# A change to a kernel

A Trainium2 kernel in raw Bass. Each change is traced through the code before it is run; then its result is given, and at the end why.

## The inputs

From the reference program:

~~~python
kernel_name = 'mk_adaln_d1_jaxref_r8_fc0b66'
~~~

The reference program's inputs, by name, type and shape:

~~~text
L0_attn_x: float32 [8, 1024, 128]
L0_attn_ln1_w: float32 [128]
L0_attn_ln1_b: float32 [128]
L0_attn_q_w: float32 [64, 128]
L0_attn_q_b: float32 [64]
L0_attn_k_w: float32 [64, 128]
L0_attn_k_b: float32 [64]
L0_attn_v_w: float32 [128, 128]
L0_attn_v_b: float32 [128]
L0_attn_o_w: float32 [128, 128]
L0_attn_o_b: float32 [128]
L0_attn_ln2_w: float32 [128]
L0_attn_ln2_b: float32 [128]
L0_attn_f1_w: float32 [512, 128]
L0_attn_f1_b: float32 [512]
L0_attn_f2_w: float32 [128, 512]
L0_attn_f2_b: float32 [128]
L0_ffn_gate_w: float32 [16, 128]
L0_ffn_gate_bias: float32 [16]
L0_ffn_w1: float32 [16, 64, 128]
L0_ffn_w2: float32 [16, 128, 64]
L0_ffn_w3: float32 [16, 64, 128]
L0_ffn_ws1: float32 [64, 128]
L0_ffn_ws2: float32 [128, 64]
L0_ffn_ws3: float32 [64, 128]
L0_c: float32 [8, 128]
L0_wmod: float32 [128, 768]
~~~

## The kernel

This version passes the check below. Parts that the changes do not touch are left out, as marked.

~~~python
from contextlib import ExitStack
import concourse.bass as bass
from concourse import mybir
F32 = mybir.dt.float32
F32R = mybir.dt.float32r
BF16 = mybir.dt.bfloat16
ALU = mybir.AluOpType
ACT = mybir.ActivationFunctionType
AX = mybir.AxisListType
P = 128
D = 128
F = 64
NSEQ = 8
STEPS = 8
TILES = 4
W = TILES * P
E = 16
NG = 4
UNITS = 8
ALLU = UNITS + 1
FC = 4
LN_EPS = 1e-5
ATTN_EPS = 1e-6
MASKED = -1e30
SENTINEL = -2e30
CHOSEN = 2e30
MLP_SLOT = 6
GA, SB, CB, GB = range(4)
ROW_SA, ROW_CA, ROW_GA = range(3)
def layer_kernel(nc, a):
    x_v = a["x"].rearrange("(q s t p) d -> q s p t d", q=2, s=STEPS, t=TILES)
    out_v = a["out"].rearrange("(q s t p) d -> q s p t d", q=2, s=STEPS, t=TILES)
    with ExitStack() as ctx:
        def sb(name, shape, dt=F32):
            return ctx.enter_context(nc.sbuf_tensor(name, shape, dt))
        def ps(name, shape):
            return ctx.enter_context(nc.psum_tensor(name, shape, F32))
        def sem(name):
            return ctx.enter_context(nc.semaphore(name))
# ... lines 40 to 55 left out
        modr = sb("modr", [P, 3, NSEQ, D])
# ... lines 57 to 100 left out
        X = sb("X", [P, 2, TILES, D])
# ... lines 102 to 138 left out
        GLO_POOL = (3, 5)
        def wait_glo(eng, s, i):
            mine = [k for k in range(2 * FC) if (k in GLO_POOL) == (i in GLO_POOL)]
            eng.wait_ge(g_lo_pool if i in GLO_POOL else g_lo_dve, len(mine) * s + mine.index(i) + 1)
        def yT_of(q):
            return psY[:, :] if q else psP[:, 1, :]
        scores, nums, kv = psP[:, :, 0:P], psR[:, :, 0:D + 1], psR[:, 0, D + 4:2 * D + 5]
        small_in, attn_in, moe_in = sem("small_in"), sem("attn_in"), sem("moe_in")
        s_silu, s_cb, s_modr_ps, s_modr_cp, s_modc_ps, s_setup = (
            sem(n) for n in ("c_silu", "c_spread", "modr_ps", "modr_copied", "modc_ps", "setup_step"))
        s_fold_ps, s_wvo, s_vb_ps, s_modr, s_weights, s_pool0 = (
            sem(n) for n in ("fold_ps", "wvo_ready", "vbias_ps", "modr_ready", "weights_ready", "pool_consts"))
        xa_in = [sem("xa_in0"), sem("xa_in1")]
# ... lines 152 to 165 left out
        S = {n: sem(n) for n in names}
# ... lines 167 to 172 left out
        ROUTE = 13
        def iterations(eng, iteration):
            iteration(None, 0, 1, 2)
            with eng.Fori(1, STEPS - 2) as t:
                iteration(t - 1, t, t + 1, t + 2)
            iteration(STEPS - 3, STEPS - 2, STEPS - 1, None)
            iteration(STEPS - 2, STEPS - 1, None, None)
            iteration(STEPS - 1, None, None, None)
        wait_value = {e.engine: e.alloc_register("wait_value") for e in (nc.sync, nc.tensor, nc.vector)}
        def stand_alone(eng, semaphore, value):
            if not isinstance(value, int):
                eng.reg_mov(wait_value[eng.engine], value)
                value = wait_value[eng.engine]
            eng.wait_ge(small_in, 16 * len(SMALL))
            eng.wait_ge(semaphore, value)
        def seq(s, q):
            return s // 2 + NSEQ // 2 * q
        def wide(row, n=TILES):
            return row.unsqueeze(1).to_broadcast([P, n, row.shape[-1]])
        raw_w1, raw_w3, raw_w2 = X, Xo, h2T
        raw_f1, raw_f2 = g, gu
        raw_sh = hid
        raw_qk = y
        raw_v = o
        wmod = xg
        raw_vw, raw_owT = o[:, 0, 0, :], o[:, 0, 1, :]
        wvo = o[:, 0, 2, :]
        ln1b_sp, vb_sp = o[:, 1, 0, :], o[:, 1, 1, :]
        LN1W, LN1B, LN2W, LN2B, QB, KB, VB, F2B = range(8)
        cspread = x1
        flat = lambda t3: t3[:, :, :, :].rearrange("p a b c -> p (a b c)")
        SMALL = [(cT[:, :], "cT"), (flat(wmod)[:, 0:6 * D], "wmod"), (vecs[:, :], "vecs"), (f1b[:, :], "f1b")]
        ATTN = [(raw_vw, "v_w"), (raw_owT, "o_wT"), (raw_qk[:, :], "qk_wT"), (ident[:, :], "ident"),
                (causal[:, :], "causal"), (carry[:, :], "carry"), (raw_f1[:, 0, :], "f1_wT"),
                (ob_row[:, :], "o_b_row"), (gb_row[:, :], "gate_b_row")]
        MOE = [(flat(raw_w1), "w1T"), (flat(raw_w3), "w3T"), (raw_w2[:, :, :].rearrange("p a b -> p (a b)"), "w2T"),
# ... lines 209 to 214 left out
            def rows_of(view, q, s):
                return view[q, bass.ds(s, 1), :, :, :].rearrange("o p t d -> (o p) t d")
            def load_x(dst, loaded, s):
                for q in range(2):
                    sp.dma_start(dst[:, q, :, :], rows_of(x_v, q, s)).then_inc(loaded[q], 16)
            def get(places, done):
                for dst, name in places:
                    sp.dma_start(dst, a[name]).then_inc(done, 16)
# ... lines 223 to 241 left out
                    sp.wait_ge(X_ready, 2 * s + 2)
                    sp.dma_start(Xo[:, :, :, :], X[:, :, :, :]).then_inc(Xo_ready, 16)
                if c is not None:
                    for q in range(2):
                        stand_alone(sp, stored[q], 16 * c + 16)
            iterations(sp, iteration)
        @block.tensor
        def _(pe):
            def product(out, w_h, w_l, x_h, x_l, start=True, stop=True):
                pe.matmul(out, w_h, x_h, start=start, stop=False)
                pe.matmul(out, w_l, x_h, start=False, stop=False)
                return pe.matmul(out, w_h, x_l, start=False, stop=stop)
            pe.wait_ge(small_in, 16 * len(SMALL))
            pe.wait_ge(s_cb, 1)
            wm = flat(wmod)
            for b in range(NSEQ):
                pe.matmul(banks[b][:, 0:3 * D], cspread[:, b // TILES, b % TILES, :], wm[:, 0:3 * D],
                          start=True, stop=True).then_inc(s_modr_ps, 1)
            pe.wait_ge(s_modr_cp, NSEQ)
            for j in range(4):
                last = pe.matmul(psA[:, j * NSEQ:(j + 1) * NSEQ], wm[:, (2 + j) * D:(3 + j) * D], silu_c[:, :],
                                 start=True, stop=True)
            last.then_inc(s_modc_ps, 1)
            pe.wait_ge(attn_in, 16 * len(ATTN))
            pe.matmul(psB[:, 0:D], raw_vw, raw_owT, start=True, stop=True)
            for k in range(2):
                for q in range(2):
                    pe.matmul(psC[:, k:k + 1], raw_qk[:, (2 * k + q) * P:(2 * k + q + 1) * P], vecs[:, LN1B:LN1B + 1],
                              start=(q == 0), stop=(q == 1))
            for c in range(FC):
                last = pe.matmul(psY[:, c:c + 1], raw_f1[:, 0, c * P:(c + 1) * P], vecs[:, LN2B:LN2B + 1],
# ... lines 273 to 277 left out
            def transposes(bank, src, done):
                for t in range(TILES):
                    last = pe.transpose(bank[:, t * P:(t + 1) * P], src[:, t, :], ident[:, :])
                last.then_inc(done, 1)
            def p_transpose(p, q):
                pe.wait_ge(u1_ready, 2 * p + q + 1)
                if q == 0 and not (isinstance(p, int) and p == 0):
                    pe.wait_ge(sc_ready, TILES * p)
                transposes(psP[:, q, :], u1[:, q, :, :], u1T_ps)
            def p_v(p, q):
                pe.wait_ge(u1hi, 2 * p + q + 1)
                pe.wait_ge(u1lo, 2 * p + q + 1)
                for t in range(TILES):
                    cols = slice(t * P, (t + 1) * P)
                    last = product(psP[:, q, cols], u1T_h[:, q, cols], u1T_l[:, q, cols], wv_h[:, :], wv_l[:, :])
                last.then_inc(v_ps, 1)
            def p_qk(p, k):
                pe.wait_ge(v_ready, 2 * p + k + 1)
                for q in range(2):
                    last = product(psP[:, k, :], wqk_h[:, 2 * k + q, :], wqk_l[:, 2 * k + q, :],
                                   u1T_h[:, q, :], u1T_l[:, q, :], start=(q == 0), stop=(q == 1))
                last.then_inc(k_ps if k else q_ps, 1)
            def p_kt(p):
                pe.wait_ge(q_relu, p + 1)
                pe.wait_ge(kT_ready, p + 1)
                for t in range(TILES):
                    last = pe.transpose(psP[:, 0, t * P:(t + 1) * P], kT[:, t * P:(t + 1) * P], ident[:, :])
                last.then_inc(kt_ps, 1)
            def a_scores(c, s, t):
                if t == 0:
                    pe.wait_ge(qT_ready, s + 1)
                    pe.wait_ge(kT_ready, s + 1)
                    pe.wait_ge(kt_ready, s + 1)
                    pe.wait_ge(k_relu, s + 1)
                    if c is not None:
                        pe.wait_ge(out_ready, 2 * c + 1)
                else:
                    pe.wait_ge(sc_ready, TILES * s + t)
                cols = slice(t * P, (t + 1) * P)
                for q in range(2):
                    rows = slice(F * q, F * q + F)
                    last = pe.matmul(scores[:, q, :], kT[rows, cols], qT[rows, cols], start=True, stop=True)
                last.then_inc(sc_ps, 1)
            def a_sums(s, t):
                if t == 0:
                    pe.wait_ge(v_ready, 2 * s + 2)
                    pe.wait_ge(state_ready, s + 1)
                    if not (isinstance(s, int) and s == 0):
                        pe.wait_ge(tanh_done, s)
                        pe.wait_ge(combT_ready, s)
                else:
                    pe.wait_ge(x1_ready, TILES * s + t)
                for q in range(2):
                    rows = slice(F * q, F * q + F)
                    pe.matmul(kv[rows, :], kt[:, t, rows], v1[:, q, t, :], start=True, stop=True)
                pe.wait_ge(sc_ready, TILES * s + t + 1)
                if t:
                    pe.wait_ge(state_sum, TILES * s + t)
                cols = slice(t * P, (t + 1) * P)
                for q in range(2):
                    rows = slice(F * q, F * q + F)
                    pe.matmul(nums[:, q, :], scT[:, t % 2, q, :], v1[:, q, t, :], start=True, stop=False)
                    last = pe.matmul(nums[:, q, :], qT[rows, cols], state[rows, :], start=False, stop=True)
                last.then_inc(num_ps, 1)
            def a_transpose2(s, q):
                pe.wait_ge(u2b_ready if q else u2_ready, s + 1)
                transposes(psR[:, q, :], un[:, q, :, :], u2T_ps)
            def a_f1(c, s, i):
                q, j = i // FC, i % FC
                if j == 0:
                    pe.wait_ge(u2hi_dve if q else u2hi, s + 1)
                    pe.wait_ge(u2lo, 2 * s + q + 1)
                if c is not None and i == 0:
# ... lines 351 to 357 left out
            def a_f2(s, i):
                q, j = i // FC, i % FC
                pe.wait_ge(g_hi, 2 * FC * s + i + 1)
                wait_glo(pe, s, i)
                product(psR[:, q, :], f2_h[:, j, :], f2_l[:, j, :], ghi[:, i % 3, :], glo[:, i % 3, :],
                        start=(j == 0), stop=(j == FC - 1)).then_inc(f2_ps, 1)
            def a_y2T(s, q):
                pe.wait_ge(y2_ready, 2 * s + q + 1)
                for t in range(TILES):
                    last = pe.transpose(psR[:, q, t * P:(t + 1) * P], y2[:, q, t * P:(t + 1) * P], ident[:, :])
                last.then_inc(y2T_ps, 1)
            def a_transpose3(s, q):
                pe.wait_ge(u3b_ready if q else u3_ready, s + 1)
                transposes(psR[:, q, :], un[:, q, :, :], u3T_ps)
            def a_gate(s):
                pe.wait_ge(h2_ready, 2 * s + 2)
                for k in range(8):
                    last = pe.matmul(psR[:, 0, k * E:(k + 1) * E], h2T[:, k // TILES, (k % TILES) * P:(k % TILES + 1) * P],
                                     gate_w[:, :], start=True, stop=True)
                last.then_inc(gate_ps, 1)
            def a_parts(s):
                stand_alone(pe, parts_ready, s + 1)
                wb = psR[:, 1, :].bitcast(BF16)
                for k in range(8):
                    last = pe.transpose(wb[0:3 * E, k * P:(k + 1) * P], parts[:, k, :], ident_b[:, :])
                last.then_inc(parts_ps, 1)
            def c_up(c, n, s):
                q, uu = n // ALLU, n % ALLU
                if uu == 0:
                    pe.wait_ge(h2hi, 2 * c + q + 1)
                    pe.wait_ge(h2lo, 2 * c + q + 1)
                if uu == UNITS:
                    pe.wait_ge(hid_ready, 2 * ALLU * c + n)
                    product(psC[:, :], w1_h[:, uu, :], w1_l[:, uu, :], h2_h[:, q, :], h2_l[:, q, :]).then_inc(w1_ps, 1)
                    return
                first = isinstance(c, int) and c == 0 and n == 0
                if first:
                    pe.wait_ge(gelu_done, 2 * FC)
                else:
                    pe.wait_ge(silu_done, 2 * ALLU * c + n - (uu == 0))
                if n == MLP_SLOT and s is not None:
                    pe.wait_ge(gelu_done, 2 * FC * s + 2 * FC - 1)
                product(psA[:, :], w1_h[:, uu, :], w1_l[:, uu, :], h2_h[:, q, :], h2_l[:, q, :]).then_inc(w1_ps, 1)
                if not first:
                    pe.wait_ge(gu_ready, 2 * UNITS * c + UNITS * q + uu)
                if n == MLP_SLOT and s is not None:
                    pe.wait_ge(gelu_done, 2 * FC * s + 2 * FC)
                product(psB[:, :], w3_h[:, uu, :], w3_l[:, uu, :], h2_h[:, q, :], h2_l[:, q, :]).then_inc(w3_ps, 1)
            def c_comb(c, n):
                q, uu = n // ALLU, n % ALLU
                if uu == UNITS:
                    return
                if n == 0:
                    pe.wait_ge(combT_ready, c + 1)
                if n:
                    pe.wait_ge(hid_ready, 2 * ALLU * c + n)
                pe.matmul(psC[:, :], sel[:, uu, :], combT[:, q * W:(q + 1) * W], start=True, stop=True).then_inc(comb_ps, 1)
            def c_down(c, n, s):
                q, uu = n // ALLU, n % ALLU
                pe.wait_ge(hid_hi, 2 * ALLU * c + n + 1)
                pe.wait_ge(hid_lo, 2 * ALLU * c + n + 1)
                if n == ALLU:
                    pe.wait_ge(y_ready, 2 * c + 1)
                if n == 0 and s is None:
                    pe.wait_ge(out_ready, 2 * c)
                rows = slice(0, P) if uu < UNITS else slice(F, P)
                product(psY[:, :], w2_h[rows, uu, :], w2_l[rows, uu, :], hid_h[rows, n % 3, :], hid_l[rows, n % 3, :],
                        start=(uu == 0), stop=(uu == UNITS)).then_inc(w2_ps, 1)
            def c_yT(c, q):
                pe.wait_ge(y_ready, 2 * c + q + 1)
                if q == 0:
                    pe.wait_ge(k_relu, min(c + 3, STEPS) if isinstance(c, int) else c + 3)
                for t in range(TILES):
                    last = pe.transpose(yT_of(q)[:, t * P:(t + 1) * P], y[:, t * P:(t + 1) * P], ident[:, :])
                last.then_inc(yT_ps, 1)
# ... lines 433 to 441 left out
            a_scores(None, 0, 1)
            a_sums(0, 0)
            def iteration(c, s, p, m):
                for n in range(2 * ALLU + 2):
# ... lines 446 to 448 left out
                        if c is None:
                            pe.wait_ge(s_weights, 2)
                            pe.wait_ge(moe_in, 16 * len(MOE))
                        for i in range(2 * FC + 2):
                            if i < 2 * FC:
                                a_f1(c, s, i)
                            if c is not None and i == 1:
                                c_down(c, n - 2, s)
                            if c is not None and i == 2 * FC:
                                c_up(c, n, s)
                                c_comb(c, n)
                            if i >= 2:
                                a_f2(s, i - 2)
                    if s is not None and n == 18:
                        c_up(s, 0, None)
                    if p is not None and n == 17:
                        p_kt(p)
                    if c is not None and shared:
                        c_down(c, n - 2, s)
                    if c is not None and 1 <= n < 2 * ALLU and not mlp:
                        c_up(c, n, s)
                    if s is not None and 1 <= n < TILES - 1:
                        a_scores(None, s, n + 1)
                    if p is not None and n == 3:
                        p_transpose(p, 0)
                        p_transpose(p, 1)
                    if s is not None and n == 7:
                        a_y2T(s, 0)
                        a_y2T(s, 1)
                    if c is not None and 1 <= n < 2 * ALLU and not mlp:
                        c_comb(c, n)
                    if s is not None and n == 11:
                        a_transpose3(s, 0)
                        a_transpose3(s, 1)
                    if s is not None and n == 12:
                        a_gate(s)
                    if p is not None and n == 5:
                        p_qk(p, 0)
                    if s is not None and n == 5:
                        a_transpose2(s, 0)
                        a_transpose2(s, 1)
                    if p is not None and n == 5:
                        p_qk(p, 1)
                    if p is not None and n == 2 * ALLU + 1:
                        a_scores(None, p, 1)
                    if c is not None and n >= 2 and not shared and not mlp:
                        c_down(c, n - 2, s)
                    if s is not None and 1 <= n < TILES:
                        a_sums(s, n)
                    if p is not None and n == 4:
                        p_v(p, 0)
                        p_v(p, 1)
                    if c is not None and n == 12:
                        c_yT(c, 0)
                    if p is not None and n == 18:
                        a_scores(c, p, 0)
                    if s is not None and n == 18:
                        a_parts(s)
                if s is not None:
                    c_comb(s, 0)
                if p is not None:
                    a_sums(p, 0)
                if c is not None:
                    c_yT(c, 1)
            iterations(pe, iteration)
        @block.scalar
        def _(act):
            act.wait_ge(small_in, 16 * len(SMALL))
            act.activation(silu_c[:, :], cT[:, :], ACT.Silu).then_inc(s_silu, 1)
            def normalise(dst, src, name, q):
                for t in range(TILES):
                    k = q * TILES + t
                    last = act.activation(dst[:, q, t, :], src[:, q, t, :], ACT.Identity, scale=rstd[name][:, k:k + 1],
                                          bias=shift[name][:, k:k + 1])
                return last
            def m_norm(m, q):
                act.wait_ge(shift_done["x"], m + 1)
                normalise(u, xa, "x", q).then_inc(u_ready, 1)
            def p_norm(p, q):
                act.wait_ge(shift_done["h"], p + 1)
                if not (isinstance(p, int) and p == 0):
                    act.wait_ge(kT_ready, p)
                normalise(u1, h, "h", q).then_inc(u1_ready, 1)
            def p_u1hi(p, q):
                act.wait_ge(u1T_ps, 2 * p + q + 1)
                act.activation(u1T_h[:, q, :], psP[:, q, :], ACT.Copy).then_inc(u1hi, 1)
            def p_exp(p, k):
                act.wait_ge(k_ps if k else q_ps, p + 1)
                act.activation((eQ, eK)[k].rearrange("p t d -> p (t d)"), psP[:, k, :], ACT.Exp, bias=bq[:, k:k + 1])
            def p_relu(p, k):
                if k == 0 and not (isinstance(p, int) and p == 0):
                    act.wait_ge(num_ps, TILES * p)
                act.activation((qT, kT)[k][:, :], psP[:, k, :], ACT.Relu, bias=bq[:, k:k + 1]).then_inc(k_relu if k else q_relu, 1)
            def p_kt(p):
                act.wait_ge(kt_ps, p + 1)
                act.activation(kt[:, :, :].rearrange("p t d -> p (t d)"), psP[:, 0, :], ACT.Copy).then_inc(kt_ready, 1)
            def a_norm2(s):
                act.wait_ge(shift_done["x1"], s + 1)
                normalise(un, x1, "x1", 1).then_inc(u2b_ready, 1)
            def a_norm3(s):
                act.wait_ge(shift_done["X"], s + 1)
                normalise(un, X, "X", 1).then_inc(u3b_ready, 1)
            def a_u2hi(s):
                act.wait_ge(u2T_ps, 2 * s + 1)
                act.activation(u2T_h[:, 0, :], psR[:, 0, :], ACT.Copy).then_inc(u2hi, 1)
            def a_gelu(s, i):
                act.wait_ge(f1_ps, 2 * FC * s + i + 1)
                if i >= 2:
                    act.wait_ge(g_hi, 2 * FC * s + i - 1)
                    wait_glo(act, s, i - 2)
                act.activation(gf[:, i % 2, :], (psA, psB)[i % 2][:, :], ACT.Gelu,
                               bias=f1bias[:, i % FC:i % FC + 1]).then_inc(gelu_done, 1)
            def a_y2(s, q):
                act.wait_ge(f2_ps, 2 * FC * s + FC * q + FC)
                b = seq(s, q)
                act.activation(y2[:, q, :], psR[:, q, :], ACT.Identity, scale=modc[:, GA, bass.ds(b, 1)],
                               bias=gaf2b[:, bass.ds(b, 1)]).then_inc(y2_ready, 1)
            def a_h2(s, q):
                act.wait_ge(u3T_ps, 2 * s + q + 1)
                b = seq(s, q)
                act.activation(h2T[:, q, :], psR[:, q, :], ACT.Identity, scale=modc[:, CB, bass.ds(b, 1)],
                               bias=modc[:, SB, bass.ds(b, 1)]).then_inc(h2_ready, 1)
            def a_tanh(s):
                act.wait_ge(gate_ps, s + 1)
                act.activation(th[:, :, :].rearrange("p k e -> p (k e)"), psR[:, 0, 0:8 * E], ACT.Tanh,
                               scale=0.5).then_inc(tanh_done, 1)
            def a_combT(s):
                act.wait_ge(parts_ps, s + 1)
                act.activation(combT[:, :], psR[0:3 * E, 1, :].bitcast(BF16), ACT.Copy).then_inc(combT_ready, 1)
            def c_silu(c, n):
                uu = n % ALLU
                act.wait_ge(w1_ps, 2 * ALLU * c + n + 1)
                if uu < UNITS:
                    act.activation(g[:, n % 2, :], psA[:, :], ACT.Silu).then_inc(silu_done, 1)
                else:
                    act.activation(g[F:P, n % 2, :], psC[0:F, :], ACT.Silu).then_inc(silu_done, 1)
            def c_hi(c, n):
                act.wait_ge(hid_ready, 2 * ALLU * c + n + 1)
                rows = slice(0, P) if n % ALLU < UNITS else slice(F, P)
                act.activation(hid_h[rows, n % 3, :], hid[rows, n % 3, :], ACT.Copy).then_inc(hid_hi, 1)
            def c_y(c, q):
                act.wait_ge(w2_ps, 2 * ALLU * c + ALLU * q + ALLU)
                act.activation(y[:, :], psY[:, :], ACT.Copy,
                               scale=modc[:, GB, bass.ds(seq(c, q), 1)]).then_inc(y_ready, 1)
# ... lines 593 to 605 left out
            def iteration(c, s, p, m):
                for n in range(2 * ALLU + 2):
                    if n == MLP_SLOT and s is not None:
# ... lines 609 to 618 left out
                        a_y2(s, 1)
                    else:
                        if c is not None and n == ALLU + 2:
                            c_y(c, 0)
# ... lines 623 to 644 left out
                        p_exp(p, 1)
                    if p is not None and n == 7:
                        p_relu(p, 0)
                        p_relu(p, 1)
                    if m is not None and n == 8:
                        m_norm(m, 0)
                    if m is not None and n == 9:
                        m_norm(m, 1)
                    if s is not None and n == 10:
                        a_norm3(s)
                    if s is not None and n == 11:
                        a_h2(s, 0)
                        a_h2(s, 1)
                    if s is not None and n == 12:
                        a_tanh(s)
                    if p is not None and n == 17:
                        p_kt(p)
                    if s is not None and n == 18:
                        c_silu(s, 0)
                        a_combT(s)
                if c is not None:
                    c_y(c, 1)
            iterations(act, iteration)
        @block.gpsimd
        def _(pool):
            pool.memset(expo[:, :], -0.5).then_inc(s_pool0, 1)
            pool.memset(minus[:, :], -1.0).then_inc(s_pool0, 1)
            pool.memset(eps[:, :], LN_EPS).then_inc(s_pool0, 1)
            pool.wait_ge(s_pool0, 3)
            def inv_std(name, s):
                pool.wait_ge(mv_done[name], s + 1)
                pool.tensor_tensor(ve[name][:, :], mv[name][:, :, 1], eps[:, :], ALU.add).then_inc(ve_done[name], 1)
                pool.tensor_tensor(negm[name][:, :], mv[name][:, :, 0], minus[:, :], ALU.mult).then_inc(negm_done[name], 1)
                pool.wait_ge(ve_done[name], s + 1)
                pool.tensor_tensor(rstd[name][:, :], ve[name][:, :], expo[:, :], ALU.pow).then_inc(rstd_done[name], 1)
                pool.wait_ge(negm_done[name], s + 1)
                pool.wait_ge(rstd_done[name], s + 1)
                pool.tensor_tensor(shift[name][:, :], negm[name][:, :], rstd[name][:, :], ALU.mult).then_inc(shift_done[name], 1)
            def modrow(r, s, q):
                row = modr[:, r, bass.ds(seq(s, q), 1), :]
                return row.to_broadcast([P, TILES, D])
            def m_scale(m, q):
                pool.wait_ge(u_ready, 2 * m + q + 1)
                pool.tensor_tensor(u[:, q, :, :], u[:, q, :, :], modrow(ROW_CA, m, q), ALU.mult).then_inc(u_scaled, 1)
            def m_shift(m, q, halves=None):
                pool.wait_ge(u_scaled, halves or 2 * m + q + 1)
                pool.tensor_tensor(h[:, q, :, :], u[:, q, :, :], modrow(ROW_SA, m, q), ALU.add).then_inc(h_ready, 1)
            def p_hb(s, p, q):
                if s is not None:
                    pool.wait_ge(x1_ready, TILES * s + TILES)
                pool.tensor_tensor(hb[:, q, :, :], h[:, q, :, :], wide(ob_row[:, :]), ALU.add).then_inc(hb_ready, 1)
            def a_gate_x1(s, q):
                pool.wait_ge(x1_ready, TILES * s + TILES)
                pool.tensor_tensor(xg[:, q, :, :], x1[:, q, :, :], modrow(ROW_GA, s, q), ALU.mult).then_inc(x1_gated, 1)
            def a_mix(s, q):
                pool.wait_ge(x1_gated, 2 * s + q + 1)
                pool.wait_ge(xb_in[q], 16 * s + 16)
                pool.tensor_tensor(xg[:, q, :, :], xg[:, q, :, :], xb[:, q, :, :], ALU.add).then_inc(xg_ready, 1)
            def a_glo(s, i):
                pool.wait_ge(g_hi, 2 * FC * s + i + 1)
                pool.tensor_tensor(glo[:, i % 3, :], gf[:, i % 2, :], ghi[:, i % 3, :].bitcast(F32),
                                   ALU.subtract).then_inc(g_lo_pool, 1)
            def a_h2lo(s, q):
                pool.wait_ge(h2hi, 2 * s + q + 1)
                pool.tensor_tensor(h2_l[:, q, :], h2T[:, q, :], h2_h[:, q, :].bitcast(F32), ALU.subtract).then_inc(h2lo, 1)
            def c_lo(c, n):
                pool.wait_ge(hid_hi, 2 * ALLU * c + n + 1)
                pool.tensor_tensor(hid_l[:, n % 3, :], hid[:, n % 3, :], hid_h[:, n % 3, :].bitcast(F32),
                                   ALU.subtract).then_inc(hid_lo, 1)
            inv_std("x", 0)
            pool.wait_ge(s_modr, 1)
            m_scale(0, 0)
            m_shift(0, 0, halves=2)
            inv_std("h", 0)
            for q in range(2):
                p_hb(None, 0, q)
            inv_std("x", 1)
            pool.wait_ge(u1_ready, 2)
            for q in range(2):
                m_scale(1, q)
                m_shift(1, q)
            inv_std("h", 1)
            def iteration(c, s, p, m):
                for n in range(2 * ALLU + 2):
                    if c is not None and 1 <= n <= 2 * ALLU:
                        c_lo(c, n - 1)
                    if s is not None and n == 4:
                        inv_std("x1", s)
                    if s is not None and n == 5:
                        if c is None:
                            pool.wait_ge(s_modr, 2)
                        a_gate_x1(s, 0)
                    if s is not None and n == MLP_SLOT:
                        a_mix(s, 0)
                        a_glo(s, 3)
                        a_gate_x1(s, 1)
                        a_glo(s, 5)
                        a_mix(s, 1)
                    if p is not None and n == MLP_SLOT:
                        p_hb(s, p, 0)
                        p_hb(s, p, 1)
                    if m is not None and n == 7:
                        inv_std("x", m)
                    if s is not None and n == 9:
                        inv_std("X", s)
                    if m is not None and n == 10:
# ... lines 751 to 765 left out
        def _(dve):
            link = [0]
            def chain(ins):
                link[0] += 1
                ins.then_inc(s_setup, 1)
                dve.wait_ge(s_setup, link[0])
            def bn(name, src, k):
                return dve.bn_stats(stats[name][:, k, :], src)
            def aggregate(name, s):
                stand_alone(dve, st_done[name], s + 1)
                for k in range(8):
                    last = dve.bn_aggr(mv[name][:, k, :], stats[name][:, k, :])
                last.then_inc(mv_done[name], 1)
            def normalise(dst, src, name, q):
                for t in range(TILES):
                    k = q * TILES + t
                    last = dve.tensor_scalar(dst[:, q, t, :], src[:, q, t, :], mv[name][:, k, 0:1],
                                             rstd[name][:, k:k + 1], ALU.subtract, ALU.mult)
                return last
            def m_stats(m, k):
                if k % TILES == 0:
                    dve.wait_ge(xa_in[k // TILES], 16 * m + 16)
                last = bn("x", xa[:, k // TILES, k % TILES, :], k)
                if k == 7:
                    last.then_inc(st_done["x"], 1)
            def p_stats(p, q, halves=None):
                dve.wait_ge(h_ready, halves or 2 * p + q + 1)
                for t in range(TILES):
                    last = bn("h", h[:, q, t, :], q * TILES + t)
                if q:
                    last.then_inc(st_done["h"], 1)
                    aggregate("h", p)
            def p_u1lo(p, q):
                dve.wait_ge(u1hi, 2 * p + q + 1)
                dve.tensor_tensor(u1T_l[:, q, :], psP[:, q, :], u1T_h[:, q, :].bitcast(F32), ALU.subtract).then_inc(u1lo, 1)
            def p_v(p, q):
                dve.wait_ge(v_ps, 2 * p + q + 1)
                dve.tensor_tensor(v1[:, q, :, 0:D], psP[:, q, :].rearrange("p (t d) -> p t d", t=TILES),
                                  wide(vb_row[:, :]), ALU.add).then_inc(v_ready, 1)
            def p_elu(p, k):
                dve.wait_ge(k_relu if k else q_relu, p + 1)
                dve.scalar_tensor_tensor(out=(qT, kT)[k][:, :], in0=(eQ, eK)[k].rearrange("p t d -> p (t d)"), scalar=1.0,
                                         in1=(qT, kT)[k][:, :], op0=ALU.min, op1=ALU.add).then_inc(kT_ready if k else qT_ready, 1)
            def a_mask(s, t):
                dve.wait_ge(sc_ps, TILES * s + t + 1)
                if t >= 2:
                    dve.wait_ge(num_ps, TILES * s + t - 1)
                dve.tensor_tensor(scT[:, t % 2, :, :], scores, wide(causal[:, :], 2), ALU.mult).then_inc(sc_ready, 1)
            def a_x1(s, t):
# ... lines 815 to 819 left out
                if t:
                    dve.wait_ge(state_sum, n - 1)
                dve.tensor_tensor(state[:, :], state[:, :], kv, ALU.add).then_inc(state_sum, 1)
                dve.tensor_scalar(den[:, t % 2, :], nums[:, :, D], ATTN_EPS, None, ALU.add).then_inc(den_ready, 1)
                dve.wait_ge(den_ready, n)
                dve.reciprocal(rden[:, t % 2, :], den[:, t % 2, :]).then_inc(rden_ready, 1)
# ... lines 826 to 833 left out
            def a_x1stats(s, t):
                dve.wait_ge(x1_ready, TILES * s + t + 1)
                for q in range(2):
                    last = bn("x1", x1[:, q, t, :], q * TILES + t)
                if t == TILES - 1:
                    last.then_inc(st_done["x1"], 1)
            def a_norm2(s):
                dve.wait_ge(rstd_done["x1"], s + 1)
                normalise(un, x1, "x1", 0).then_inc(u2_ready, 1)
            def a_u2hi(s):
                dve.wait_ge(u2T_ps, 2 * s + 2)
                dve.tensor_copy(u2T_h[:, 1, :], psR[:, 1, :]).then_inc(u2hi_dve, 1)
            def a_u2lo(s, q):
                dve.wait_ge(u2hi_dve if q else u2hi, s + 1)
                dve.tensor_tensor(u2T_l[:, q, :], psR[:, q, :], u2T_h[:, q, :].bitcast(F32), ALU.subtract).then_inc(u2lo, 1)
            def a_ghi(s, i):
                dve.wait_ge(gelu_done, 2 * FC * s + i + 1)
                dve.tensor_copy(ghi[:, i % 3, :], gf[:, i % 2, :]).then_inc(g_hi, 1)
                if i not in GLO_POOL:
                    dve.wait_ge(g_hi, 2 * FC * s + i + 1)
                    dve.tensor_tensor(glo[:, i % 3, :], gf[:, i % 2, :], ghi[:, i % 3, :].bitcast(F32),
                                      ALU.subtract).then_inc(g_lo_dve, 1)
            def a_X(s, q):
                dve.wait_ge(y2T_ps, 2 * s + q + 1)
                dve.wait_ge(xg_ready, 2 * s + q + 1)
                if q == 0 and not (isinstance(s, int) and s == 0):
                    dve.wait_ge(Xo_ready, 16 * s)
                dve.tensor_tensor(X[:, q, :, :], psR[:, q, :].rearrange("p (t d) -> p t d", t=TILES), xg[:, q, :, :],
                                  ALU.add).then_inc(X_ready, 1)
            def a_stats3(s, q):
                dve.wait_ge(X_ready, 2 * s + q + 1)
                for t in range(TILES):
                    last = bn("X", X[:, q, t, :], q * TILES + t)
                if q:
                    last.then_inc(st_done["X"], 1)
            def a_norm3(s):
                dve.wait_ge(rstd_done["X"], s + 1)
                normalise(un, X, "X", 0).then_inc(u3_ready, 1)
            def a_h2hi(s, q):
                dve.wait_ge(h2_ready, 2 * s + q + 1)
                dve.tensor_copy(h2_h[:, q, :], h2T[:, q, :]).then_inc(h2hi, 1)
            def a_route(s, link):
# ... lines 876 to 898 left out
                elif link == 5:
                    last = dve.tensor_reduce(rank[:, :], gt[:, :, :, :].rearrange("p k g e -> p (k g) e"), AX.X, ALU.add)
                elif link == 6:
                    last = dve.tensor_scalar(penalty[:, :, :].rearrange("p k g -> p (k g)"), rank[:, :], 1.5, MASKED,
                                             ALU.is_ge, ALU.mult)
                elif link == 7:
                    pen = penalty[:, :, :].unsqueeze(3).to_broadcast([P, 8, NG, E // NG])
                    last = dve.tensor_tensor(cand[:, :, 0:E].rearrange("p k (g e) -> p k g e", g=NG),
                                             biased[:, :, :].rearrange("p k (g e) -> p k g e", g=NG), pen, ALU.add)
                elif link == 8:
                    for k in range(8):
# ... lines 910 to 919 left out
                elif link == 12:
                    for dst in (rest[:, :, :], parts[:, :, E:2 * E]):
                        last = dve.tensor_tensor(dst, comb[:, :, :], parts[:, :, 0:E], ALU.subtract)
                else:
                    last = dve.tensor_tensor(parts[:, :, 2 * E:3 * E], rest[:, :, :], parts[:, :, E:2 * E], ALU.subtract)
                    last.then_inc(parts_ready, 1)
                    return
                last.then_inc(route, 1)
            def c_gu(c, n):
                q, uu = n // ALLU, n % ALLU
                dve.wait_ge(silu_done, 2 * ALLU * c + n + 1)
                if uu == UNITS:
                    dve.tensor_tensor(hid[F:P, n % 3, :], psC[F:P, :], g[F:P, n % 2, :], ALU.mult).then_inc(hid_ready, 1)
                    return
                i = 2 * UNITS * c + UNITS * q + uu + 1
                dve.wait_ge(w3_ps, i)
                dve.tensor_tensor(gu[:, n % 2, :], psB[:, :], g[:, n % 2, :], ALU.mult).then_inc(gu_ready, 1)
            def c_hidden(c, n):
                q, uu = n // ALLU, n % ALLU
                if uu == UNITS:
                    return
                i = 2 * UNITS * c + UNITS * q + uu + 1
                dve.wait_ge(gu_ready, i)
                dve.wait_ge(comb_ps, i)
                dve.tensor_tensor(hid[:, n % 3, :], psC[:, :], gu[:, n % 2, :], ALU.mult).then_inc(hid_ready, 1)
            def c_out(c, q):
                dve.wait_ge(yT_ps, 2 * c + q + 1)
                dve.wait_ge(Xo_ready, 16 * c + 16)
                if isinstance(c, int) and c > 0:
                    dve.wait_ge(stored[q], 16 * c)
                dve.tensor_tensor(o[:, q, :, :], yT_of(q).rearrange("p (t d) -> p t d", t=TILES), Xo[:, q, :, :],
                                  ALU.add).then_inc(out_ready, 1)
            def split(hi, lo, src):
                chain(dve.tensor_copy(hi, src))
                return dve.tensor_tensor(lo, src, hi.bitcast(F32), ALU.subtract)
            def sign_of(v, sign):
                chain(dve.tensor_scalar(sign, v, 0.0, 2.0, ALU.is_ge, ALU.mult))
                chain(dve.tensor_scalar(sign, sign, 1.0, None, ALU.subtract))
            def clamp(v, sign):
                chain(dve.tensor_tensor(v, v, sign, ALU.mult))
                return dve.scalar_tensor_tensor(out=v, in0=v, scalar=0.25, in1=sign, op0=ALU.max, op1=ALU.mult)
            dve.memset(v1[:, :, :, D:D + 1], 1.0)
            dve.memset(cand[:, :, E:E + 4], SENTINEL)
            dve.memset(state[:, :], 0.0).then_inc(state_ready, 1)
            dve.wait_ge(s_silu, 1)
            dve.tensor_copy(flat(cspread).rearrange("p (b m) -> p b m", b=NSEQ),
                            silu_c[:, :].unsqueeze(2).to_broadcast([P, NSEQ, P])).then_inc(s_cb, 1)
            for k in range(8):
                m_stats(0, k)
            aggregate("x", 0)
            for b in range(NSEQ):
                dve.wait_ge(s_modr_ps, b + 1)
                dve.tensor_copy(modr[:, :, b, :], banks[b][:, 0:3 * D].rearrange("p (r d) -> p r d", r=3)).then_inc(s_modr_cp, 1)
            dve.wait_ge(s_modr_cp, NSEQ)
            row = lambda r: modr[:, r, :, :].rearrange("p b d -> p (b d)")
            dve.tensor_scalar(row(ROW_CA), row(ROW_CA), 1.0, None, ALU.add).then_inc(s_modr, 1)
            modrow = lambda r: modr[:, r, NSEQ // 2:NSEQ // 2 + 1, :].to_broadcast([P, TILES, D])
            dve.wait_ge(s_modr, 1)
            dve.wait_ge(u_ready, 2)
            dve.tensor_tensor(u[:, 1, :, :], u[:, 1, :, :], modrow(ROW_CA), ALU.mult).then_inc(u_scaled, 1)
            dve.wait_ge(u_scaled, 2)
            dve.tensor_tensor(h[:, 1, :, :], u[:, 1, :, :], modrow(ROW_SA), ALU.add).then_inc(h_ready, 1)
            dve.wait_ge(small_in, 16 * len(SMALL))
            dve.wait_ge(s_fold_ps, 1)
            chain(dve.tensor_copy(wvo, psB[:, 0:D]))
            dve.tensor_copy(ln1b_sp, vecs[:, LN1B:LN1B + 1].to_broadcast([P, P]))
            dve.tensor_copy(vb_sp, vecs[:, VB:VB + 1].to_broadcast([P, P])).then_inc(s_wvo, 1)
            for q in range(2):
                p_stats(0, q, halves=2)
            dve.wait_ge(s_modc_ps, 1)
            dve.tensor_tensor(bq[:, :], psC[:, 0:2], vecs[:, QB:QB + 2], ALU.add)
            dve.tensor_tensor(f1bias[:, :], psY[:, 0:FC], f1b[:, :], ALU.add)
            chain(dve.tensor_copy(modc[:, :, :], psA[:, 0:4 * NSEQ].rearrange("p (j b) -> p j b", j=4)))
            dve.wait_ge(attn_in, 16 * len(ATTN))
            dve.tensor_scalar(gb_row[:, :], gb_row[:, :], 0.5, None, ALU.add)
            qk = raw_qk[:, :]
            chain(dve.tensor_scalar(qk, qk, vecs[:, LN1W:LN1W + 1], None, ALU.mult))
# ... lines 997 to 1004 left out
            def split_moe(hi, lo, src):
                return split(hi[:, 0:UNITS, :].rearrange("p a b -> p (a b)"), lo[:, 0:UNITS, :].rearrange("p a b -> p (a b)"), src)
# ... lines 1007 to 1009 left out
            split(f1_h[:, :, :].rearrange("p a b -> p (a b)"), f1_l[:, :, :].rearrange("p a b -> p (a b)"), raw_f1[:, 0, :])
            chain(dve.tensor_scalar(modc[:, CB, :], modc[:, CB, :], 1.0, None, ALU.add))
            for gate in (GA, GB):
                sign_of(modc[:, gate, :], rank[:, 0:NSEQ])
                chain(clamp(modc[:, gate, :], rank[:, 0:NSEQ]))
            chain(dve.tensor_scalar(gaf2b[:, :], modc[:, GA, :], vecs[:, F2B:F2B + 1], None, ALU.mult))
            p_v(0, 0)
# ... lines 1017 to 1020 left out
            p_elu(0, 0)
            sign_of(row(ROW_GA), flat(un))
            p_elu(0, 1)
            split(f2_h[:, :, :].rearrange("p a b -> p (a b)"), f2_l[:, :, :].rearrange("p a b -> p (a b)"), raw_f2[:, 0, :])
# ... lines 1025 to 1027 left out
            a_mask(0, 1)
            clamp(row(ROW_GA), flat(un)).then_inc(s_modr, 1)
            def rest_of_setup(n):
                if n == 0:
                    for q in range(2):
                        p_stats(1, q)
                elif n == 1:
                    split_moe(w2_h, w2_l, raw_w2[:, :, :].rearrange("p a b -> p (a b)")).then_inc(s_weights, 1)
            route_slots = {13: (0, 3), 14: (3, 6), 15: (6, 9), 16: (9, 11), 17: (11, 14)}
            def iteration(c, s, p, m):
                for n in range(2 * ALLU + 2):
                    if n == MLP_SLOT and s is not None:
                        for i in range(2 * FC):
                            a_ghi(s, i)
                            if m is not None:
                                m_stats(m, i)
                    links = list(range(*route_slots.get(n, (0, 0)))) if s is not None else []
                    if n == 2 * ALLU - 1:
                        while len(links) > 1:
# ... lines 1047 to 1071 left out
                        if c is None:
                            rest_of_setup(n)
                    if p is not None and n == 4:
                        p_v(p, 0)
                        p_v(p, 1)
                    if s is not None and n == 4:
                        a_norm2(s)
                    if s is not None and n == 5:
                        a_u2lo(s, 0)
                        a_u2hi(s)
                        a_u2lo(s, 1)
                    if s is not None and n == 7:
                        a_X(s, 0)
                        a_X(s, 1)
                        a_stats3(s, 0)
                    if p is not None and n == 11:
                        p_elu(p, 0)
                        p_elu(p, 1)
                    if s is not None and n == 10:
                        a_norm3(s)
                    if c is not None and n == 1:
                        a_h2hi(c, 1)
                    if s is not None and n == 12:
                        a_h2hi(s, 0)
                    if c is not None and n == 12:
                        c_out(c, 0)
                    if m is not None and n == 17:
                        p_stats(m, 0)
                    if p is not None and n == 18:
                        a_mask(p, 0)
                    if s is not None and n == 18:
                        c_gu(s, 0)
                    if m is not None and n == 18:
                        p_stats(m, 1)
                if p is not None:
                    a_mask(p, 1)
                if s is not None:
                    c_hidden(s, 0)
                if c is not None:
                    c_out(c, 1)
            iterations(dve, iteration)
def kernel(**inputs):
    import ml_dtypes
    import numpy as np
    import concourse.bacc as bacc
    from concourse.bass_utils import run_bass_kernel_spmd
    def get(name):
        return np.asarray(inputs["L0_" + name])
    qT, kT = get("attn_q_w").T, get("attn_k_w").T
    none = np.zeros_like(qT)
    two = lambda v: np.concatenate([v, v])
    vecs = [get("attn_ln1_w"), get("attn_ln1_b"), get("attn_ln2_w"), get("attn_ln2_b"), two(get("attn_q_b")),
            two(get("attn_k_b")), get("attn_v_b"), get("attn_f2_b")]
    chunks = lambda wT: wT.reshape(-1, P, wT.shape[1]).transpose(1, 0, 2).reshape(P, -1)
    w2 = get("ffn_w2").transpose(0, 2, 1).reshape(E * F, D)
    index = np.arange(P)
    group = np.arange(NG)
    spread = np.arange(3 * E)[:, None, None] % E == 2 * np.arange(UNITS)[:, None] + index // F
    arrays = {
# ... lines 1131 to 1142 left out
        "lower": np.tile((group < group[:, None]).astype(np.float32).reshape(1, -1), (P, 1)),
        "carry": np.tile((np.arange(STEPS) % 2 == 0).astype(np.float32), (P, 1)),
# ... lines 1145 to 1148 left out
    a = {n: nc.dram_tensor(f"in_{n}", v.shape, mybir.dt.from_np(v.dtype), kind="ExternalInput").ap()
# ... lines 1150 to 1152 left out
    a["out"] = nc.dram_tensor("out", arrays["x"].shape, F32, kind="ExternalOutput").ap()
# ... lines 1154 to 1157 left out
~~~

## The check

Each version is built for the chip and then run in the instruction-level simulator with its race detector on. The run must end, and the outputs must be finite and agree with the reference within bounds. A version can fail by a data race, a semaphore race, a deadlock, NaN or inf, wrong values, a read of memory that it has not written, or a refusal by the build. The simulator fills memory that was never written with NaN and refuses most reads of bytes that still belong to an earlier tile. The race detector takes semaphore waits and drains, with what follows from them, as order. Queue order serves between TensorE's matmuls and transposes, except in the row-tile case below; on another engine it does not order a compute instruction's write after an earlier compute instruction's read, whatever the distance. It also counts as data races, when nothing orders them, two engines on one PSUM bank and 32-partition quadrant, reads included; two matmuls from different row tiles of one tiling mode into one bank and quadrant; and two Pool instructions in which different Q7 cores both read or both write the same 16 partitions, the cores being counted from each operand's start partition. A wait on an engine's compute instruction covers its earlier compute instructions. Most reads of SBUF or PSUM bytes last written under another tensor's name are refused, padding included.

## Change 1, to the kernel above

~~~diff
--- before.py
+++ after.py
@@ -185,6 +185,7 @@
                 value = wait_value[eng.engine]
             eng.wait_ge(small_in, 16 * len(SMALL))
             eng.wait_ge(semaphore, value)
+        row_order = sorted(range(NSEQ), key=lambda b: b % (NSEQ // 2))
         def seq(s, q):
             return s // 2 + NSEQ // 2 * q
         def wide(row, n=TILES):
@@ -254,7 +255,7 @@
             pe.wait_ge(small_in, 16 * len(SMALL))
             pe.wait_ge(s_cb, 1)
             wm = flat(wmod)
-            for b in range(NSEQ):
+            for b in row_order:
                 pe.matmul(banks[b][:, 0:3 * D], cspread[:, b // TILES, b % TILES, :], wm[:, 0:3 * D],
                           start=True, stop=True).then_inc(s_modr_ps, 1)
             pe.wait_ge(s_modr_cp, NSEQ)
@@ -461,7 +462,7 @@
                                 a_f2(s, i - 2)
                     if s is not None and n == 18:
                         c_up(s, 0, None)
-                    if p is not None and n == 17:
+                    if p is not None and n == (17 if c is not None else 9):
                         p_kt(p)
                     if c is not None and shared:
                         c_down(c, n - 2, s)
@@ -489,7 +490,7 @@
                         a_transpose2(s, 1)
                     if p is not None and n == 5:
                         p_qk(p, 1)
-                    if p is not None and n == 2 * ALLU + 1:
+                    if p is not None and n == (2 * ALLU + 1 if c is not None else 13):
                         a_scores(None, p, 1)
                     if c is not None and n >= 2 and not shared and not mlp:
                         c_down(c, n - 2, s)
@@ -500,13 +501,15 @@
                         p_v(p, 1)
                     if c is not None and n == 12:
                         c_yT(c, 0)
-                    if p is not None and n == 18:
+                    if p is not None and n == (18 if c is not None else 11):
                         a_scores(c, p, 0)
+                    if p is not None and c is None and n == 14:
+                        a_sums(p, 0)
                     if s is not None and n == 18:
                         a_parts(s)
                 if s is not None:
                     c_comb(s, 0)
-                if p is not None:
+                if p is not None and c is not None:
                     a_sums(p, 0)
                 if c is not None:
                     c_yT(c, 1)
@@ -657,7 +660,7 @@
                         a_h2(s, 1)
                     if s is not None and n == 12:
                         a_tanh(s)
-                    if p is not None and n == 17:
+                    if p is not None and n == (17 if c is not None else 10):
                         p_kt(p)
                     if s is not None and n == 18:
                         c_silu(s, 0)
@@ -732,7 +735,7 @@
                         inv_std("x1", s)
                     if s is not None and n == 5:
                         if c is None:
-                            pool.wait_ge(s_modr, 2)
+                            pool.wait_ge(s_modr, NSEQ // 2 + 1)
                         a_gate_x1(s, 0)
                     if s is not None and n == MLP_SLOT:
                         a_mix(s, 0)
@@ -967,12 +970,15 @@
             for k in range(8):
                 m_stats(0, k)
             aggregate("x", 0)
-            for b in range(NSEQ):
-                dve.wait_ge(s_modr_ps, b + 1)
+            for i, b in enumerate(row_order):
+                dve.wait_ge(s_modr_ps, i + 1)
                 dve.tensor_copy(modr[:, :, b, :], banks[b][:, 0:3 * D].rearrange("p (r d) -> p r d", r=3)).then_inc(s_modr_cp, 1)
-            dve.wait_ge(s_modr_cp, NSEQ)
+                if i % 2:
+                    dve.wait_ge(s_modr_cp, i + 1)
+                    for k in (b - NSEQ // 2, b):
+                        last = dve.tensor_scalar(modr[:, ROW_CA, k, :], modr[:, ROW_CA, k, :], 1.0, None, ALU.add)
+                    last.then_inc(s_modr, 1)
             row = lambda r: modr[:, r, :, :].rearrange("p b d -> p (b d)")
-            dve.tensor_scalar(row(ROW_CA), row(ROW_CA), 1.0, None, ALU.add).then_inc(s_modr, 1)
             modrow = lambda r: modr[:, r, NSEQ // 2:NSEQ // 2 + 1, :].to_broadcast([P, TILES, D])
             dve.wait_ge(s_modr, 1)
             dve.wait_ge(u_ready, 2)
@@ -1084,7 +1090,7 @@
                         a_X(s, 0)
                         a_X(s, 1)
                         a_stats3(s, 0)
-                    if p is not None and n == 11:
+                    if p is not None and n == (11 if c is not None else 9):
                         p_elu(p, 0)
                         p_elu(p, 1)
                     if s is not None and n == 10:
@@ -1097,7 +1103,7 @@
                         c_out(c, 0)
                     if m is not None and n == 17:
                         p_stats(m, 0)
-                    if p is not None and n == 18:
+                    if p is not None and n == (18 if c is not None else 12):
                         a_mask(p, 0)
                     if s is not None and n == 18:
                         c_gu(s, 0)
~~~

### Trace

1. The hunks in order.
 - `row_order` is new: NSEQ = 8 and key `b % 4` give [0, 4, 1, 5, 2, 6, 3, 7].
 - PE setup: the eight matmuls into `banks[b]` follow `row_order` (`s_modr_ps`).
 - PE `p_kt(p)`: n = 17 becomes 9 when c is None (`psP[:, 0]`, `kt_ps`).
 - PE `a_scores(None, p, 1)`: n = 19 becomes 13 when c is None (`scores` in psP, `sc_ps`).
 - PE `a_scores(c, p, 0)`: n = 18 becomes 11. `a_sums(p, 0)` is added at n = 14 and dropped from the tail when c is None (psR, `num_ps`).
 - ACT `p_kt`: n = 17 becomes 10 (`kt`, `kt_ready`).
 - Pool: the wait on `s_modr` goes from 2 to 5.
 - DVE setup: copies follow `row_order`, and the +1 on ROW_CA is done per pair of rows, with four increments of `s_modr`.
 - DVE `p_elu`: n = 11 becomes 9. DVE `a_mask(p, 0)`: n = 18 becomes 12.

2. Which iterations change? `iterations` calls `iteration(None, 0, 1, 2)` first. The Fori body and the last three calls all have c not None. So only c = None, s = 0, p = 1, m = 2 changes.

3. Does the setup order pair each copy with its bank? PE's i-th matmul goes to `banks[row_order[i]]`. DVE runs `dve.wait_ge(s_modr_ps, i + 1)` and copies `banks[b]` with the same list. i = 0: bank 0 at 1. i = 1: bank 4 at 2. i = 5: bank 6 at 6. i = 7: bank 7 at 8. PE matmuls complete in program order, so each count names its bank, and two engines do not meet in one. PE still waits for `s_modr_cp` 8 before reusing PSUM.

4. Does the +1 read finished copies? At i = 1, b = 4, the wait is `s_modr_cp` 2 and k runs over (0, 4). At i = 3, b = 5, k is (1, 5), wait 4. At i = 7, b = 7, k is (3, 7), wait 8. The Trainium skill page on VectorE says a same-engine read after write needs a semaphore; that wait supplies it. Each of the eight rows gets +1 exactly once. The operands are [P, D] slices in SBUF with an immediate, legal for the engine.

5. Do consumers of `s_modr` still wait enough? Value 1 comes after rows 0 and 4. Pool `m_scale(0, 0)` uses seq(0, 0) = 0, and the DVE multiply uses row NSEQ // 2 = 4. Pool `m_scale(1, q)` uses rows 0 and 4, since 1 // 2 = 0. ROW_SA of those rows was copied before the same increment. `clamp(row(ROW_GA), ...)` raises the count to 4 + 1 = 5, and Pool's `pool.wait_ge(s_modr, NSEQ // 2 + 1)` is 5, at n = 5. Rows 1 and 5, for m = 2, are used after that wait. `sign_of(row(ROW_GA), ...)` comes after the wait for `s_modr_cp` 8. All increments are from DVE, so no two engines compete on the count. This part closes.

6. Can PE reach n = 9 and pass `p_kt(1)`? It waits `q_relu` 2 and `kT_ready` 2. ACT runs `p_relu(1, 0)` and `p_relu(1, 1)` at n = 7, after `num_ps` 4, which PE gives with `a_sums(0, 3)` at n = 3. DVE `p_elu` at n = 9 waits on `q_relu` and `k_relu` 2. So PE's transposes into `psP[:, 0, :]` follow the relu read of that bank. The exp read comes earlier on ACT. This closes.

7. ACT `p_kt(1)` at n = 10 waits `kt_ps` 2, from PE n = 9, and overwrites `kt`. The last reader is `a_sums(0, 3)`, covered by ACT's wait for `num_ps` 4. ACT's `a_norm3(0)` stands before it in the body and needs only statistics of X. No cycle.

8. PE n = 11: `a_transpose3` comes first and waits `u3_ready` and `u3b_ready` (DVE and ACT n = 10). Then `a_scores(None, 1, 0)` waits `qT_ready`, `kT_ready`, `kt_ready` and `k_relu` at 2. These are supplied by DVE n = 9, ACT n = 10 and ACT n = 7. It writes `scores` after the ACT read of psP bank 0. DVE at n = 12 runs `a_h2hi(0, 0)`, then `a_mask(1, 0)` waiting `sc_ps` 5, and gives `sc_ready` 5. PE n = 13 `a_scores(None, 1, 1)` waits exactly `TILES * 1 + 1` = 5, then overwrites psP. DVE n = 12 does not depend on PE n = 13. This closes too.

9. Does the added `a_sums(1, 0)` at n = 14 have its waits met? With s = 1 the guard `not (isinstance(s, int) and s == 0)` is true, so PE executes `pe.wait_ge(tanh_done, 1)` and `pe.wait_ge(combT_ready, 1)`. `tanh_done` 1 comes from ACT n = 12 after PE's `a_gate(0)` at n = 12, which is earlier on PE.

10. Who gives `combT_ready` 1? The printed increment is in `a_combT(s)`: `act.wait_ge(parts_ps, s + 1)` and then the copy with `.then_inc(combT_ready, 1)`. For s = 0 it is called at ACT n = 18 and waits `parts_ps` 1. That count is raised by `last.then_inc(parts_ps, 1)` in PE's `a_parts(0)`, whose call is `if s is not None and n == 18`.

11. PE is therefore stopped at n = 14 on `combT_ready` >= 1, while the instruction that enables it stands four slots later in the same stream. Could an earlier `a_parts` or `a_combT` supply it? `a_parts(0)` waits for `parts_ready` 1, which DVE raises as the last routing link, in slot 17 (`17: (11, 14)`) of the iteration for s = 0. No routing precedes that iteration. The left-out lines before the loop cannot have valid parts, and `c_comb(s, 0)` at the iteration's end waits `combT_ready` s + 1, so the count is one per s. In the old placement `a_sums(1, 0)` was in the tail, after `a_parts(0)`. The wait was satisfiable there.

12. Could PE slip past? A wait on PE's in-order sequencer holds all later instructions, and only LDWEIGHTS is pulled ahead of in-flight matmuls. `a_parts` transposes are not. ACT eventually stops in `a_combT(0)`, and DVE stops on later PE results.

13. `state_ready` 2 depends on left-out lines of `a_x1`; the verdict does not need it. The PSUM question of `nums` in psR bank 1 against `a_parts`' later writes there also stays behind the block.

14. Weighing: the setup reorder closes by counts, and the earlier score steps close by their waits. The one fault is certain on every schedule: PE waits for `combT_ready` 1 before its own `a_parts(0)`. No race or wrong value was found ahead of it. The forecast is a deadlock in the first iteration.

Verdict before the run: it deadlocks (chance of passing: 3 in 100).

### Result

The version deadlocked.

~~~text
DeadlockException: Deadlock detected!
simulate(): machine quiescent with 34 timeline(s) still parked — deadlock:
  core 0 I-2575: parked on SemWait { wait: SyncWait { sync_type: semaphore, id: 201, ant_name: Some("w1_ps"), wait_mode: sem_ge_imm, wait_value: Some(1), wait_reg: None }, receive_overhead_ns: 8 }
  core 0 I-3357: parked on SemWait { wait: SyncWait { sync_type: semaphore, id: 126, ant_name: Some("mean_var_h"), wait_mode: sem_ge_imm, wait_value: Some(3), wait_reg: None }, receive_overhead_ns: 35 }
  core 0 I-4226: parked on SemWait { wait: SyncWait { sync_type: semaphore, id: 204, ant_name: Some("silu_done"), wait_mode: sem_ge_imm, wait_value: Some(1), wait_reg: None }, receive_overhead_ns: 11 }
  core 0 I-534: parked on SemWait { wait: SyncWait { sync_type: semaphore, id: 200, ant_name: Some("combT_ready"), wait_mode: sem_ge_imm, wait_value: Some(1), wait_reg: None }, receive_overhead_ns: 29 }
[cut]
~~~

## Trying a fix

Steps 10 and 11 found it: the PE entry, I-534, is parked on `combT_ready` 1 at the added `a_sums(p, 0)`. Dropping the wait would let `a_parts` overwrite `nums` in psR bank 1. A repair must run the sums after `a_parts(0)`, in the tail; other hoists stay.

~~~diff
--- before.py
+++ after.py
@@ -504,11 +504,9 @@
                     if p is not None and n == (18 if c is not None else 11):
                         a_scores(c, p, 0)
-                    if p is not None and c is None and n == 14:
-                        a_sums(p, 0)
                     if s is not None and n == 18:
                         a_parts(s)
                 if s is not None:
                     c_comb(s, 0)
-                if p is not None and c is not None:
+                if p is not None:
                     a_sums(p, 0)
                 if c is not None:
~~~

PE now issues `a_parts(0)` before it waits for `combT_ready` 1, and ACT's `c_silu(0, 0)` gets `w1_ps` 1 from `c_up` at n = 18, so the cycle opens. Counts of `num_ps` and `sc_ps` keep their order. The remaining risk is an alias or wait in left-out lines that the earlier score steps or the split `s_modr` disturb. The printed waits cover every known reader, so a pass is expected. Chance of passing: 87 in 100.

The patched version passed the check.

The pass confirms that the tail call ends the deadlock; the patched version was not run on a chip. The patch cures the fault and gives up only the early `a_sums(1, 0)`. "must run the sums after `a_parts(0)`, in the tail" is too narrow: n = 18 behind `a_parts(s)` also meets the wait's need. That `nums` would be overwritten assumes a DVE read placed in left-out lines. The kept hunks were not tested singly.

## Why change 1 failed

The rule comes from the code's waits and from in-order issue: a wait cannot be met when the increment it needs depends on an instruction that the same engine issues later. Before the change, the tail call stood behind `a_parts(s)`, so the same wait could be met. A chip would hang too (not run): the debugging page of the Trainium skill names an unsatisfiable set of semaphore waits as a usual cause of hangs.

The trace in hindsight. Steps 9 to 11 decided it, and they hold. The setup counts also recount: order [0, 4, 1, 5, 2, 6, 3, 7], four `s_modr` increments plus `clamp` giving 5. One detail of step 12 is false: ACT does not stop in `a_combT(0)`. At n = 18 `c_silu(0, 0)` comes first in ACT's body and waits `w1_ps` 1, which PE's blocked `c_up(0, 0, None)` would raise, so ACT stops there, as the parked `w1_ps` wait indicates. DVE then stops at `silu_done` 1, on an ACT result, and only through it on PE. The verdict does not change, because PE's own blocked wait is the same. Step 11 partly rested on left-out lines before the loop; the parked wait on `combT_ready` 1 settles that doubt. The patched version keeps the new setup order and the earlier `p_kt`, `p_elu`, `a_scores` and `a_mask` slots, so its pass supports steps 3 to 8 in the simulator only. It does not settle the question of step 13, `state_ready` at n = 14, since that call is gone.

To carry over. When a call is moved earlier in an engine's in-order stream, list every wait inside it with its actual arguments, and check that no increment it needs depends on an instruction the same engine issues later.
